# Input loading for the first stage: where the images land, the semaphores that announce them, and the waits around the buffers that held them

A Trainium2 kernel in raw Bass, reviewed for correctness before it was run.

## The reference

~~~python
import numpy as np
import jax
import jax.numpy as jnp
def _softmax(x, axis=-1):
    return jax.nn.softmax(x, axis=axis)
def _gelu(x):
    return jax.nn.gelu(x, approximate=True)
def _silu(x):
    return jax.nn.silu(x)
def _sigmoid(x):
    return jax.nn.sigmoid(x)
def _layernorm(x, axis=-1, eps=1e-05):
    m = jnp.mean(x, axis=axis, keepdims=True)
    v = jnp.var(x, axis=axis, keepdims=True)
    return (x - m) / jnp.sqrt(v + eps)
def _scatter_add(tgt, idx, src, axis=0):
    return tgt.at[idx].add(src)
def _segment_sum(src, seg, n):
    return jax.ops.segment_sum(src, seg, n)
kernel_name = 'mk_conv_seq_d2_conv_nchw256_r2_99af2b'
def setup_inputs(seed: int=0):
    np.random.seed(seed)
    _w = jnp.asarray
    def _rec_inputs():
        import jax
        import jax.numpy as jnp
        _gk = jax.random.key(seed)
        x = -0.0003929 + 0.9999 * jax.random.normal(jax.random.fold_in(_gk, 1), (16, 128, 32, 32), jnp.float32)
        return x
    x = _rec_inputs()
    def _L0_conv_setup():
        import jax, jax.numpy as jnp
        from jax import lax
        import numpy as np
        S = 0.7071067811865476
        def dwt2(x):
            lo = (x[..., 0::2, :] + x[..., 1::2, :]) * S
            hi = (x[..., 0::2, :] - x[..., 1::2, :]) * S
            cA = (lo[..., 0::2] + lo[..., 1::2]) * S
            cV = (lo[..., 0::2] - lo[..., 1::2]) * S
            cH = (hi[..., 0::2] + hi[..., 1::2]) * S
            cD = (hi[..., 0::2] - hi[..., 1::2]) * S
            return (cA, cH, cV, cD)
        def _interleave(e, o, axis):
            s = jnp.stack([e, o], axis=axis)
            shp = list(e.shape)
            shp[axis] = shp[axis] * 2 if axis >= 0 else shp[axis] * 2
            out_shape = list(e.shape)
            out_shape[axis % e.ndim] *= 2
            return s.reshape(out_shape)
        def idwt2(cA, cH, cV, cD):
            lo_e = (cA + cV) * S
            lo_o = (cA - cV) * S
            lo = jnp.stack([lo_e, lo_o], axis=-1).reshape(cA.shape[:-1] + (cA.shape[-1] * 2,))
            hi_e = (cH + cD) * S
            hi_o = (cH - cD) * S
            hi = jnp.stack([hi_e, hi_o], axis=-1).reshape(cH.shape[:-1] + (cH.shape[-1] * 2,))
            r_e = (lo + hi) * S
            r_o = (lo - hi) * S
            B = lo.shape[:-2]
            H2, W = (lo.shape[-2], lo.shape[-1])
            x = jnp.stack([r_e, r_o], axis=-2).reshape(B + (2 * H2, W))
            return x
        def batchnorm_relu(x, gamma, beta, eps=1e-05):
            mean = jnp.mean(x, axis=(0, 2, 3), keepdims=True)
            var = jnp.var(x, axis=(0, 2, 3), keepdims=True)
            xn = (x - mean) * lax.rsqrt(var + eps)
            return jax.nn.relu(xn * gamma[None, :, None, None] + beta[None, :, None, None])
        key = jax.random.key(seed)
        ks = jax.random.split(key, 4)
        return {'x': jax.random.normal(ks[0], (16, 128, 32, 32), dtype=jnp.float32), 'conv_w': jax.random.normal(ks[1], (128, 128), dtype=jnp.float32) * 0.05, 'bn_gamma': jnp.ones((128,), jnp.float32), 'bn_beta': jnp.zeros((128,), jnp.float32), 'convW_w': jax.random.normal(ks[2], (128, 256, 3, 3), dtype=jnp.float32) * 0.02, 'convW_b': jnp.zeros((128,), jnp.float32), 'bnW_gamma': jnp.ones((128,), jnp.float32), 'bnW_beta': jnp.zeros((128,), jnp.float32)}
    _L0_conv_all = _L0_conv_setup()
    _L0_conv_in = {k: v for k, v in _L0_conv_all.items() if k in ('conv_w', 'bn_gamma', 'bn_beta', 'convW_w', 'convW_b', 'bnW_gamma', 'bnW_beta')}
    del _L0_conv_all
    def _L1_conv_setup():
        import jax, jax.numpy as jnp
        import numpy as np
        KSIZE = 3
        def median_blur(x, k):
            pad = (k - 1) // 2
            xp = jnp.pad(x, ((0, 0), (0, 0), (pad, pad), (pad, pad)))
            B, C, H, W = x.shape
            patches = jnp.stack([xp[:, :, i:i + H, j:j + W] for i in range(k) for j in range(k)], axis=-1)
            return jnp.median(patches, axis=-1)
        key = jax.random.key(seed)
        k1, k2, k3 = jax.random.split(key, 3)
        C = 128
        x = jax.random.normal(k1, (16, C, 32, 32), dtype=jnp.float32)
        W = jax.random.normal(k2, (C, C), dtype=jnp.float32) / jnp.sqrt(jnp.float32(C))
        b = jax.random.normal(k3, (C,), dtype=jnp.float32) * 0.01
        return {'x': x, 'W': W, 'b': b}
    _L1_conv_all = _L1_conv_setup()
    _L1_conv_in = {k: v for k, v in _L1_conv_all.items() if k in ('W', 'b')}
    del _L1_conv_all
    return {'x': x, 'L0_conv_conv_w': _L0_conv_in['conv_w'], 'L0_conv_bn_gamma': _L0_conv_in['bn_gamma'], 'L0_conv_bn_beta': _L0_conv_in['bn_beta'], 'L0_conv_convW_w': _L0_conv_in['convW_w'], 'L0_conv_convW_b': _L0_conv_in['convW_b'], 'L0_conv_bnW_gamma': _L0_conv_in['bnW_gamma'], 'L0_conv_bnW_beta': _L0_conv_in['bnW_beta'], 'L1_conv_W': _L1_conv_in['W'], 'L1_conv_b': _L1_conv_in['b']}
def reference(x, L0_conv_conv_w, L0_conv_bn_gamma, L0_conv_bn_beta, L0_conv_convW_w, L0_conv_convW_b, L0_conv_bnW_gamma, L0_conv_bnW_beta, L1_conv_W, L1_conv_b):
    import jax
    import jax.numpy as jnp
    def _L0_conv_ref(x, conv_w, bn_gamma, bn_beta, convW_w, convW_b, bnW_gamma, bnW_beta):
        import jax, jax.numpy as jnp
        from jax import lax
        import numpy as np
        S = 0.7071067811865476
        def dwt2(x):
            lo = (x[..., 0::2, :] + x[..., 1::2, :]) * S
            hi = (x[..., 0::2, :] - x[..., 1::2, :]) * S
            cA = (lo[..., 0::2] + lo[..., 1::2]) * S
            cV = (lo[..., 0::2] - lo[..., 1::2]) * S
            cH = (hi[..., 0::2] + hi[..., 1::2]) * S
            cD = (hi[..., 0::2] - hi[..., 1::2]) * S
            return (cA, cH, cV, cD)
        def _interleave(e, o, axis):
            s = jnp.stack([e, o], axis=axis)
            shp = list(e.shape)
            shp[axis] = shp[axis] * 2 if axis >= 0 else shp[axis] * 2
            out_shape = list(e.shape)
            out_shape[axis % e.ndim] *= 2
            return s.reshape(out_shape)
        def idwt2(cA, cH, cV, cD):
            lo_e = (cA + cV) * S
            lo_o = (cA - cV) * S
            lo = jnp.stack([lo_e, lo_o], axis=-1).reshape(cA.shape[:-1] + (cA.shape[-1] * 2,))
            hi_e = (cH + cD) * S
            hi_o = (cH - cD) * S
            hi = jnp.stack([hi_e, hi_o], axis=-1).reshape(cH.shape[:-1] + (cH.shape[-1] * 2,))
            r_e = (lo + hi) * S
            r_o = (lo - hi) * S
            B = lo.shape[:-2]
            H2, W = (lo.shape[-2], lo.shape[-1])
            x = jnp.stack([r_e, r_o], axis=-2).reshape(B + (2 * H2, W))
            return x
        def batchnorm_relu(x, gamma, beta, eps=1e-05):
            mean = jnp.mean(x, axis=(0, 2, 3), keepdims=True)
            var = jnp.var(x, axis=(0, 2, 3), keepdims=True)
            xn = (x - mean) * lax.rsqrt(var + eps)
            return jax.nn.relu(xn * gamma[None, :, None, None] + beta[None, :, None, None])
        cA, cH, cV, cD = dwt2(x)
        proc = lambda c: batchnorm_relu(jnp.einsum('bchw,oc->bohw', c, conv_w), bn_gamma, bn_beta)
        rimg0 = idwt2(proc(cA), proc(cH), proc(cV), proc(cD))
        a1, h1, v1, d1 = dwt2(x)
        a2, h2, v2, d2 = dwt2(a1)
        a3, h3, v3, d3 = dwt2(a2)
        r3 = idwt2(a3, h3, v3, d3)
        r2 = idwt2(r3, h2, v2, d2)
        rimg1 = idwt2(r2, h1, v1, d1)
        rimg = jnp.concatenate([rimg0, rimg1], axis=1)
        y = lax.conv_general_dilated(rimg, convW_w, window_strides=(1, 1), padding='SAME', dimension_numbers=('NCHW', 'OIHW', 'NCHW'))
        y = y + convW_b[None, :, None, None]
        return batchnorm_relu(y, bnW_gamma, bnW_beta)
    def _L1_conv_ref(x, W, b):
        import jax, jax.numpy as jnp
        import numpy as np
        KSIZE = 3
        def median_blur(x, k):
            pad = (k - 1) // 2
            xp = jnp.pad(x, ((0, 0), (0, 0), (pad, pad), (pad, pad)))
            B, C, H, W = x.shape
            patches = jnp.stack([xp[:, :, i:i + H, j:j + W] for i in range(k) for j in range(k)], axis=-1)
            return jnp.median(patches, axis=-1)
        x_denoised = median_blur(x, KSIZE)
        y = jnp.einsum('bchw,oc->bohw', x_denoised, W) + b[None, :, None, None]
        return x + y
    def _gn(v, G=32, eps=1e-05):
        B_, C_, H_, W_ = v.shape
        g = v.reshape(B_, G, C_ // G, H_, W_)
        m = jnp.mean(g, axis=(2, 3, 4), keepdims=True)
        s = jnp.var(g, axis=(2, 3, 4), keepdims=True)
        return ((g - m) / jnp.sqrt(s + eps)).reshape(v.shape)
    def _ln_c(v, eps=1e-06):
        m = jnp.mean(v, axis=1, keepdims=True)
        s = jnp.var(v, axis=1, keepdims=True)
        return (v - m) / jnp.sqrt(s + eps)
    def _ln_t(v, eps=1e-05):
        m = jnp.mean(v, axis=-1, keepdims=True)
        s = jnp.var(v, axis=-1, keepdims=True)
        return (v - m) / jnp.sqrt(s + eps)
    def _to_tokens(v):
        B_, C_, H_, W_ = v.shape
        return v.reshape(B_, C_, H_ * W_).transpose(0, 2, 1)
    def _from_tokens(t, like):
        B_, C_, H_, W_ = like.shape
        return t.transpose(0, 2, 1).reshape(B_, C_, H_, W_)
    x = _L0_conv_ref(x, L0_conv_conv_w, L0_conv_bn_gamma, L0_conv_bn_beta, L0_conv_convW_w, L0_conv_convW_b, L0_conv_bnW_gamma, L0_conv_bnW_beta)
    x = _L1_conv_ref(x, L1_conv_W, L1_conv_b)
    return x
_drawn_inputs = setup_inputs
def setup_inputs(seed=0):
    import zlib
    import numpy as np
    out = dict(_drawn_inputs(seed))
    spreads = {'L0_conv_bn_gamma': (1.0, 0.2),
     'L0_conv_bn_beta': (0.0, 0.1),
     'L0_conv_convW_b': (0.0, 0.8),
     'L0_conv_bnW_gamma': (1.0, 0.2),
     'L0_conv_bnW_beta': (0.0, 0.1)}
    factors = {'L1_conv_b': 4.446}
    for name, (base, spread) in spreads.items():
        noise = np.random.default_rng([zlib.crc32(name.encode()), seed]).standard_normal(out[name].shape)
        drawn = base * np.exp(spread * noise) if base else spread * noise
        out[name] = jnp.asarray(drawn.astype(out[name].dtype))
    for name, factor in factors.items():
        out[name] = (out[name] * factor).astype(out[name].dtype)
    return out
~~~

## The kernel before

This version passed the check below.

Parts that the change does not touch are left out, as marked.

~~~python
import concourse.bass as bass
from concourse import mybir
from contextlib import ExitStack
def wavelet_conv_median_kernel(nc, x, w1_t, w3_t, w2_t, vectors, out):
    fp32 = mybir.dt.float32
    ALU = mybir.AluOpType
    ACT = mybir.ActivationFunctionType
    IMAGES, CH, H, W = x.shape
    PIX = H * W
    HALF = PIX // 2
    BANDS = 4
    BAND = PIX // BANDS
    DIAG = BANDS - 1
    BANK = 512
    BH, BW = H // 2, W // 2
    KY = KX = 3
    PITCH = W + 1
    COLS = H * PITCH + 1
    ROWS = H + 1
    EPS = 1e-5
    LOW = -1.0e30
    PAIRS = IMAGES // 2
    R_HALF, X_HALF = 0, 1
    WARM_UP, KEEP_WARM = 8, 30
    RING = 8
    FILLS = {n: 1 for n in range(10, 16)}
    PRE = (4, 5)
    BY_DVE = (0, 2)
    BY_POOL = tuple(n for n in range(IMAGES) if n not in BY_DVE)
    SUMMED = (3, 6, 9, 12)
    OWN = [n for n in range(IMAGES) if n not in SUMMED]
    BN3_AT, FINISH_AT = 7, (16, 19, 22, 25, 28, 31, 34, 37, 40)
    HALVED = (0, 1, IMAGES - 2, IMAGES - 1)
    UNITS = [(n, row, rows) for n in range(IMAGES)
             for row, rows in (((0, H // 2), (H // 2, H // 2)) if n in HALVED else ((0, H),))]
    PARTS_ALL = 2 * len(UNITS)
    def last_unit(n):
        return max(u for u, unit in enumerate(UNITS) if unit[0] == n)
    x_img = x.rearrange("n c h w -> c n (h w)")
    out_img = out.rearrange("n c h w -> c n (h w)")
    ctx = ExitStack()
    with ctx:
        def sb(name, shape, dt=fp32):
            return ctx.enter_context(nc.sbuf_tensor(name, shape, dt))
        def sem(name):
            return ctx.enter_context(nc.semaphore(name))
        def at(ap, off, dims):
            return bass.AP(ap.tensor, ap.offset + off, [list(ap.ap[0])] + [list(d) for d in dims])
        y = sb("y", [CH, (IMAGES * ROWS + 1) * W])
        z = sb("z", [CH, IMAGES, PIX])
        raw = [sb(f"raw{k}", [CH, PIX]) for k in range(2)]
        xu03 = [sb(f"xu03_{k}", [CH, PIX]) for k in range(2)]
        ru12 = [sb(f"ru12_{k}", [CH, PIX]) for k in range(2)]
        ru03 = [sb(f"ru03_{k}", [CH, PIX]) for k in range(2)]
        ring = [raw[0], raw[1], ru03[0], ru03[1], ru12[1], ru12[0], xu03[1], xu03[0]]
        assert len(ring) == RING
        UP = BW + 1
        ODD = H * UP
        eo = sb("eo", [CH, 2 * H * UP + 1])
        wt = sb("wt", [CH, 2 * KY * KX * CH])
        v1 = sb("v1", [CH, 2 * KY * CH])
        w1 = sb("w1", [CH, CH])
        w2 = sb("w2", [CH, CH])
        unit = sb("unit", [CH, CH])
        p_kept = [sb(f"p_kept{k}", [CH, BANK]) for k in range(2)]
        sorted_cols = sb("sorted_cols", [CH, 3 * COLS])
        col_lo, col_mid, col_hi = (sorted_cols[:, k * COLS:(k + 1) * COLS] for k in range(3))
        odd_rows = [sorted_cols[:, k * HALF:(k + 1) * HALF] for k in range(2)]
        outer_taps = sorted_cols[:, PIX:PIX + 2 * KY * CH]
        unread = sorted_cols[:, PIX + 2 * KY * CH:PIX + 2 * KY * CH + PIX]
        vec = sb("vec", [CH, 6])
        g1, b1, cb3, g3, b3, cb2 = (vec[:, k:k + 1] for k in range(6))
        stats1 = sb("stats1", [CH, DIAG, PAIRS + 1, 6])
        diag_sum = sb("diag_sum", [CH, PAIRS + 1])
# ... lines 75 to 78 left out
        mv1 = sb("mv1", [CH, BANDS, 2])
        bn1 = sb("bn1", [CH, 6, BANDS])
        half_bn1 = sb("half_bn1", [CH, 2])
        y_sum = sb("y_sum", [CH, PARTS_ALL])
        y_sq = sb("y_sq", [CH, PARTS_ALL])
        neg_shift = sb("neg_shift", [CH, 1])
        sgn = sb("sgn", [CH, 1])
        zeros = sb("zeros", [CH, BANK], mybir.dt.bfloat16)
        abs_g3, neg_abs_g3, signed_b, beta_bias2 = (sb(n, [CH, 1]) for n in ("abs_g3", "neg_abs_g3", "signed_b", "beta_bias2"))
        y_total, sq_total, mean3, off3, neg_off3, sq_eps3, var3, sd3, r3, newton3, scale3, neg_scale3, shift3, shift3_bias2, mid3 = (
            sb(n, [CH, 1]) for n in ("y_total", "sq_total", "mean3", "off3", "neg_off3", "sq_eps3", "var3", "sd3", "r3",
                                     "newton3", "scale3", "neg_scale3", "shift3", "shift3_bias2", "mid3"))
        conv_ps = ctx.enter_context(nc.psum_tensor("conv_ps", [CH, 2, PIX], fp32))
        one_ps = ctx.enter_context(nc.psum_tensor("one_ps", [CH, 2, PIX], fp32))
        tmp1, tmp2 = one_ps[:, 0, :], one_ps[:, 1, :]
        x_in = [sem(f"x_in{k}") for k in range(RING)]
        raw_in = [sem(f"raw_in{k}") for k in range(2)]
        vec_in = sem("vec_in")
        w1_in = sem("w1_in")
        w2_in = sem("w2_in")
        w3_in = [sem(f"w3_in{k}") for k in range(2)]
        pads_set = sem("pads_set")
        w1_halved = sem("w1_halved")
        xu12_by_dve = sem("xu12_by_dve")
        xu12_by_pool = sem("xu12_by_pool")
        z_made = sem("z_made")
        odd_kept = sem("odd_kept")
        bands_made = sem("bands_made")
        diag_summed = sem("diag_summed")
        diag_shift_set = sem("diag_shift_set")
        dve_done = sem("dve_done")
# ... lines 110 to 156 left out
        def slot(n):
            first = n * (ROWS * W) + W
            return y[:, first:first + PIX]
        def zslot(n):
            return z[:, n, :]
        def even_rows(ap):
            return at(ap, 0, [[HALF, 2], [2 * BW, BH], [1, BW]])
        def other_rows(ap):
            return at(ap, BW, [[HALF, 2], [2 * BW, BH], [1, BW]])
        def wait_xu12(engine, n):
            if n in BY_DVE:
                engine.wait_ge(xu12_by_dve, BY_DVE.index(n) + 1)
            else:
                engine.wait_ge(xu12_by_pool, BY_POOL.index(n) + 1)
        def make_xu12(v, n):
            src = ring[n % RING]
            e, o = at(src[:, :], 0, [[2, HALF]]), at(src[:, :], 1, [[2, HALF]])
            v.tensor_tensor(slot(n)[:, 0:HALF], e, o, ALU.add)
            return v.tensor_tensor(slot(n)[:, HALF:PIX], e, o, ALU.subtract)
        def make_ru12(v, n):
            a_v = at(zslot(n), 0, [[HALF, 2], [BW, BH], [1, BW]])
            h_d = at(zslot(n), BAND, [[HALF, 2], [BW, BH], [1, BW]])
            v.tensor_tensor(even_rows(ru12[n % 2][:, :]), a_v, h_d, ALU.add)
            return v.tensor_tensor(other_rows(ru12[n % 2][:, :]), a_v, h_d, ALU.subtract)
        block = ctx.enter_context(nc.Block())
        @block.sync
        def _(sp):
            sp.dma_start(w1[:, :], w1_t).then_inc(w1_in, 16)
            w3_cols = w3_t.rearrange("c t o -> c (t o)")
            for n in range(RING):
                sp.dma_start(ring[n][:, :], x_img[:, n, :]).then_inc(x_in[n], 16)
            sp.dma_start(vec[:, :], vectors).then_inc(vec_in, 16)
            for half in (X_HALF, R_HALF):
                cols = slice(half * KY * KX * CH, (half + 1) * KY * KX * CH)
                sp.dma_start(wt[:, cols], w3_cols[:, cols]).then_inc(w3_in[half], 16)
            for n in range(RING, IMAGES):
                sp.wait_ge(x_in[n - RING], 16)
                wait_xu12(sp, n - RING)
                sp.dma_start(ring[n - RING][:, :], x_img[:, n, :]).then_inc(x_in[n - RING], 16)
            sp.dma_start(w2[:, :], w2_t).then_inc(w2_in, 16)
            for n in range(IMAGES):
                if n < 2:
                    sp.wait_ge(x_in[n], 32)
                    wait_xu12(sp, n + RING)
                else:
                    sp.wait_ge(raw_in[n % 2], 16 * (n // 2))
                    sp.wait_ge(xu03_made, n - 1)
                    sp.wait_ge(x_edges_made, n - 1)
                sp.dma_start(raw[n % 2][:, :], x_img[:, n, :]).then_inc(raw_in[n % 2], 16)
            for n in range(IMAGES - 1):
                if n in SUMMED:
                    sp.wait_ge(out_by_act, SUMMED.index(n) + 1)
                else:
                    sp.wait_ge(out_ready, OWN.index(n) + 1)
                sp.dma_start(out_img[:, n, :], slot(n)).then_inc(out_sent, 16)
            for part in range(2):
                sp.wait_ge(out_ready, len(OWN) + part)
                half = slice(part * HALF, (part + 1) * HALF)
                sp.dma_start(out_img[:, IMAGES - 1, half], slot(IMAGES - 1)[:, half]).then_inc(out_sent, 16)
            sp.wait_ge(out_sent, 16 * (IMAGES + 1))
        @block.gpsimd
        def _(pool):
            G = nc.gpsimd
            G.memset(at(y[:, :], 0, [[ROWS * W, IMAGES + 1], [1, W]]), LOW)
            G.memset(at(eo[:, :], BW, [[UP, H]]), 0.0)
            G.memset(at(eo[:, :], ODD, [[UP, H]]), 0.0).then_inc(pads_set, 1)
            def mix_taps(half, count):
                pool.wait_ge(w3_in[half], 16)
                row = [[KX * CH, KY], [1, CH]]
                left, mid, right = (at(wt[:, :], (half * KY * KX + kx) * CH, row) for kx in range(KX))
                dense = [[CH, KY], [1, CH]]
                outer = at(outer_taps, half * KY * CH, dense)
                G.tensor_tensor(outer, left, right, ALU.add).then_inc(outer_summed, 1)
                pool.wait_ge(outer_summed, count)
                G.tensor_tensor(at(v1[:, :], half * KY * CH, dense), mid, outer, ALU.add).then_inc(v1_mixed, 1)
                pool.wait_ge(v1_mixed, count)
                return G.tensor_tensor(mid, mid, outer, ALU.subtract)
            for n in BY_POOL:
                pool.wait_ge(x_in[n % RING], 16 * (n // RING + 1))
                make_xu12(G, n).then_inc(xu12_by_pool, 1)
                if n == 9:
                    mix_taps(X_HALF, 1).then_inc(x_taps_mixed, 1)
            mix_taps(R_HALF, 2).then_inc(taps_mixed, 1)
            def make_xu03(n):
                k = n % 2
                pool.wait_ge(raw_in[k], 16 * (n // 2 + 1))
                if n < 2:
                    wait_xu12(pool, IMAGES - 1 - n)
                else:
                    pool.wait_ge(y_done, 2 * (last_unit(n - 2) + 1))
                r = raw[k][:, :]
                G.tensor_tensor(at(xu03[k][:, :], 1, [[BW, H], [1, BW - 1]]), at(r, 1, [[W, H], [2, BW - 1]]),
                                at(r, 3, [[W, H], [2, BW - 1]]), ALU.subtract)
                G.tensor_tensor(at(xu03[k][:, :], HALF, [[BW, H], [1, BW - 1]]), at(r, 2, [[W, H], [2, BW - 1]]),
                                at(r, 0, [[W, H], [2, BW - 1]]), ALU.subtract).then_inc(xu03_made, 1)
            def make_ru03(n):
                k = n % 2
                pool.wait_ge(ru12_made, n + 1)
                u1, u2 = (at(ru12[k][:, :], off, [[BW, H], [1, BW]]) for off in (0, HALF))
                even = at(eo[:, :], 0, [[UP, H], [1, BW]])
                right = at(eo[:, :], 1, [[UP, H], [1, BW]])
                left = at(eo[:, :], ODD, [[UP, H], [1, BW]])
                odd = at(eo[:, :], ODD + 1, [[UP, H], [1, BW]])
                if n > 0:
                    pool.wait_ge(ru03_made, n)
                G.tensor_tensor(even, u1, u2, ALU.add)
                G.tensor_tensor(odd, u1, u2, ALU.subtract).then_inc(eo_made, 1)
                pool.wait_ge(eo_made, n + 1)
                if n < 2:
                    wait_xu12(pool, 2 + RING + n)
                else:
                    pool.wait_ge(rows_read, last_unit(n - 2) + 1)
                G.tensor_tensor(at(ru03[k][:, :], 0, [[BW, H], [1, BW]]), left, odd, ALU.subtract)
                G.tensor_tensor(at(ru03[k][:, :], HALF, [[BW, H], [1, BW]]), right, even, ALU.subtract).then_inc(ru03_made, 1)
            pool.wait_ge(pads_set, 1)
            for n in range(2):
                make_xu03(n)
            for n in range(2):
                make_ru03(n)
            for n in range(2, IMAGES):
                if n > 3:
                    pool.wait_ge(mids_read, last_unit(n - 3) + 1)
                pool.wait_ge(bands_normed, n + 1)
                pool.wait_ge(q_done, last_unit(n - 2) + 1)
                pool.wait_ge(ru03_made, n - 1)
                make_ru12(G, n).then_inc(ru12_made, 1)
                make_ru03(n)
                make_xu03(n)
            G.memset(unit[:, :], 1.0).then_inc(ones_set, 1)
            pool.wait_ge(ones_set, 1)
            G.affine_select(out=unit[:, :], in_=unit[:, :], pattern=[[-1, CH]], base=0, channel_multiplier=1,
                            compare_op=ALU.is_equal, fill=0.0).then_inc(unit_made, 1)
            def map_x1(n):
                G.tensor_scalar(slot(n), slot(n), scale3[:, :], shift3_bias2[:, :], ALU.mult, ALU.add).then_inc(x1_by_pool, 1)
            pool.wait_ge(bn3_ready, 1)
            for b in range(2):
                pool.wait_ge(half_normed, b + 1)
                G.memset(at(zslot(0), b * (H - 1) * W, [[W - 1, 2]]), 0.0).then_inc(half_ready, 1)
            map_x1(0)
            for n in range(1, IMAGES):
                pool.wait_ge(med_normed, n)
                G.memset(at(zslot(n), 0, [[(H - 1) * W, 2], [W - 1, 2]]), 0.0).then_inc(med_ready, 1)
                if n in OWN:
                    map_x1(n)
        @block.tensor
        def _(pe):
            def bank(u, b):
                return conv_ps[:, u % 2, b * BANK:(b + 1) * BANK]
            def through_w1(n):
# ... lines 306 to 311 left out
                mm.then_inc(z_made, 1)
            def taps(half, kx, ky):
                if kx is None:
                    return v1[:, (half * KY + ky) * CH:(half * KY + ky + 1) * CH]
                col = (half * KY * KX + ky * KX + kx) * CH
                return wt[:, col:col + CH]
            KY_ORDER = (1, 0, 2)
            def product(u, b, half, kx, plane, ky, start=False, stop=False, onto=False):
                n, row, rows = UNITS[u]
                dy = ky - 1
                r0, r1 = max(row, -dy), min(row + rows, H - dy)
                return nc.tensor.matmul(bank(u, b)[:, (r0 - row) * BW:(r1 - row) * BW], taps(half, kx, ky),
                                        plane[:, (r0 + dy) * BW:(r1 + dy) * BW], start=start, stop=stop, skip_group_check=onto)
            def planes(pair_of_planes):
                return pair_of_planes[:, 0:HALF], pair_of_planes[:, HALF:PIX]
            def pq_of_x(u, b, ky):
                plane = planes(slot(UNITS[u][0]))[b]
                product(u, b, X_HALF, (None, 1)[b], plane, ky, start=ky == KY_ORDER[0])
            def pq_of_r(u, b, done):
                plane = planes(ru12[UNITS[u][0] % 2][:, :])[b]
                onto = UNITS[u][0] in PRE
                for ky in KY_ORDER:
                    mm = product(u, b, R_HALF, (None, 1)[b], plane, ky, stop=ky == KY_ORDER[-1] and not onto, onto=onto)
                mm.then_inc(done, 1)
            def pq(u):
# ... lines 337 to 394 left out
            def mix(n, k):
                if n > 0:
                    pe.wait_ge(med_ready, n)
                for b in range(2):
# ... lines 399 to 402 left out
                    if n in SUMMED:
                        pe.wait_ge(x1_by_act, SUMMED.index(n) + 1)
                        mm = nc.tensor.matmul(conv_ps[:, k, half], unit[:, :], slot(n)[:, half], start=False, stop=True)
                    if b == 1 or n == IMAGES - 1:
                        mm.then_inc(mix_done, 1)
            other = len(UNITS) % 2
            pe.wait_ge(squares_summed, PARTS_ALL - 2)
            for _ in range(KEEP_WARM):
# ... lines 411 to 416 left out
            for n in range(2, IMAGES):
                if n - 2 in SUMMED:
                    pe.wait_ge(out_by_act, SUMMED.index(n - 2) + 1)
                else:
                    pe.wait_ge(out_ready, OWN.index(n - 2) + 1)
                mix(n, n % 2)
        @block.scalar
        def _(act):
            S = nc.scalar
            act.wait_ge(w1_in, 16)
            S.mul(w1[:, :], w1[:, :], 0.5).then_inc(w1_halved, 1)
            def keep_odd(n):
                act.wait_ge(z_made, n + 1)
                if n >= 2:
                    act.wait_ge(bands_made, n - 1)
                S.activation(at(odd_rows[n % 2], 0, [[BAND, 2], [BW, BH], [1, BW]]), other_rows(one_ps[:, n % 2, :]),
                             ACT.Identity).then_inc(odd_kept, 1)
            def diag_sums(src, shape, group, first=False):
                total, squares = (t[:, group:group + 1] for t in (diag_sum, diag_sq))
                if not first:
                    act.wait_ge(diag_summed, 2 * group)
                S.activation(at(unread, 0, shape), src, ACT.Identity, accum_out=total).then_inc(diag_summed, 1)
                if first:
                    act.wait_ge(diag_summed, 1)
                    S.mul(diag_neg_shift[:, :], total, -1.0 / (2 * BAND)).then_inc(diag_shift_set, 1)
                    act.wait_ge(diag_shift_set, 1)
                S.activation(at(unread, HALF, shape), src, ACT.Square, bias=diag_neg_shift[:, :], accum_out=squares).then_inc(diag_summed, 1)
            def pair_diag_sums(p):
                act.wait_ge(bands_made, 2 * p + 2)
                two = z[:, 2 * p:2 * p + 2, :].rearrange("c a q -> c (a q)")
                diag_sums(at(two, DIAG * BAND, [[PIX, 2], [1, BAND]]), [[BAND, 2], [1, BAND]], p, p == 0)
            for n in range(IMAGES):
                keep_odd(n)
                if n == min(FILLS) - 1:
                    act.wait_ge(x_taps_mixed, 1)
                    mid = at(wt[:, :], (X_HALF * KY * KX + 1) * CH, [[KX * CH, KY], [1, CH]])
                    S.mul(v1[:, X_HALF * KY * CH:2 * KY * CH], v1[:, X_HALF * KY * CH:2 * KY * CH], 0.5).then_inc(taps_halved, 1)
                    S.mul(mid, mid, 0.5).then_inc(taps_halved, 1)
                if n >= 3 and n % 2:
                    pair_diag_sums((n - 3) // 2)
            for i in range(2):
                n = IMAGES - 2 + i
                act.wait_ge(bands_made, n + 1)
                diag_sums(z[:, n, DIAG * BAND:PIX], [[1, BAND]], PAIRS - 1 + i)
            def norm_bands(n):
                for b in range(BANDS):
                    band = zslot(n)[:, b * BAND:(b + 1) * BAND]
                    ins = S.activation(band, band, ACT.Relu, bias=bn1[:, 5, b:b + 1], scale=bn1[:, 4, b:b + 1])
                    if n == 0 and b == 1:
                        ins.then_inc(first_pair_normed, 1)
                ins.then_inc(bands_normed, 1)
            def x_edges(n):
                k = n % 2
                act.wait_ge(raw_in[k], 16 * (n // 2 + 1))
                if n < 2:
                    wait_xu12(act, IMAGES - 1 - n)
                else:
                    act.wait_ge(y_done, 2 * (last_unit(n - 2) + 1))
                S.mul(at(xu03[k][:, :], 0, [[HALF + BW - 1, 2], [BW, H]]), at(raw[k][:, :], 1, [[W - 3, 2], [W, H]]),
                      -1.0).then_inc(x_edges_made, 1)
            act.wait_ge(var1_ready, 1)
            S.sqrt(bn1[:, 1, :], bn1[:, 0, :]).then_inc(sd1_ready, 1)
            for n in range(2):
                x_edges(n)
            act.wait_ge(bn1_ready, 1)
            for n in range(2):
                norm_bands(n)
            def keep_p(u):
                cols = UNITS[u][2] * BW
                act.wait_ge(p_done, u + 1)
                if u >= 2:
                    act.wait_ge(seeded, u - 1)
                S.activation(p_kept[u % 2][:, 0:cols], conv_ps[:, u % 2, 0:cols], ACT.Identity).then_inc(p_copied, 1)
            def keep_y(u, b):
                n, row, rows = UNITS[u]
                part, cols = 2 * u + b, rows * BW
                src = conv_ps[:, u % 2, b * BANK:b * BANK + cols]
                act.wait_ge(y_done, part + 1)
                S.activation(at(slot(n), row * W + b, [[2, cols]]), src, ACT.Identity, scale=sgn[:, :],
                             accum_out=y_sum[:, part:part + 1]).then_inc(y_kept, 1)
                if part == 0:
                    act.wait_ge(y_kept, 1)
                    S.mul(neg_shift[:, :], y_sum[:, 0:1], -1.0 / cols).then_inc(shift_set, 1)
                    act.wait_ge(shift_set, 1)
                S.activation(src, src, ACT.Square, bias=neg_shift[:, :], scale=sgn[:, :],
                             accum_out=y_sq[:, part:part + 1]).then_inc(squares_summed, 1)
            act.wait_ge(sgn_ready, 1)
            for u in range(2):
                keep_p(u)
            for i, n in enumerate(PRE):
                act.wait_ge(pre_done, i + 1)
                S.activation(slot(n), one_ps[:, i, :], ACT.Identity).then_inc(pre_kept, 1)
            norm_bands(2)
            def put_early(u, b):
                n = UNITS[u][0]
                act.wait_ge(pre_kept, PRE.index(n) + 1)
                act.wait_ge(squares_summed, 2 * (u - 2) + b + 1)
                S.activation(conv_ps[:, u % 2, b * BANK:(b + 1) * BANK], slot(n)[:, b * BANK:(b + 1) * BANK],
                             ACT.Identity).then_inc(pre_put, 1)
            for u in range(len(UNITS)):
                n, row, rows = UNITS[u]
                for b in range(2):
                    keep_y(u, b)
                    if u + 2 < len(UNITS) and UNITS[u + 2][0] in PRE:
                        put_early(u + 2, b)
                if u + 2 < len(UNITS):
                    keep_p(u + 2)
                if u == last_unit(n):
                    if n + 2 < IMAGES:
                        x_edges(n + 2)
                    if n + 3 < IMAGES:
                        norm_bands(n + 3)
            act.wait_ge(var3_ready, 1)
            S.sqrt(sd3[:, :], var3[:, :]).then_inc(sd3_ready, 1)
            act.wait_ge(bn3_ready, 1)
            act.wait_ge(med_made, 1)
            for b in range(2):
                half = z[:, 0, b * BANK:(b + 1) * BANK]
                S.activation(half, half, ACT.Relu, bias=shift3[:, :], scale=scale3[:, :]).then_inc(half_normed, 1)
            def norm_median(n):
                act.wait_ge(med_made, n + 1)
                S.activation(zslot(n), zslot(n), ACT.Relu, bias=shift3[:, :], scale=scale3[:, :]).then_inc(med_normed, 1)
            for n in range(1, IMAGES):
                norm_median(n)
                if n in SUMMED:
                    S.activation(slot(n), slot(n), ACT.Relu, bias=shift3[:, :], scale=scale3[:, :]).then_inc(x1_by_act, 1)
                if n - 2 in SUMMED:
                    act.wait_ge(mix_done, n - 1)
                    S.activation(slot(n - 2), conv_ps[:, n % 2, :], ACT.Identity, bias=cb2).then_inc(out_by_act, 1)
        @block.vector
        def _(dve):
            count = [0]
            def after(back=0):
                dve.wait_ge(dve_done, count[0] - back)
            def step(ins):
                count[0] += 1
                ins.then_inc(dve_done, 1)
            def chain(*args, op):
                step(op(*args))
                after()
            V = nc.vector
            V.memset(zeros[:, :], 0.0).then_inc(warm, 1)
            def split_x(n):
                dve.wait_ge(x_in[n % RING], 16 * (n // RING + 1))
                make_xu12(V, n).then_inc(xu12_by_dve, 1)
            def bands(n):
                dve.wait_ge(odd_kept, n + 1)
                even = even_rows(one_ps[:, n % 2, :])
                odd = at(odd_rows[n % 2], 0, [[BAND, 2], [BW, BH], [1, BW]])
                V.tensor_tensor(at(zslot(n), 0, [[HALF, 2], [BW, BH], [1, BW]]), even, odd, ALU.add)
                V.tensor_tensor(at(zslot(n), BAND, [[HALF, 2], [BW, BH], [1, BW]]), even, odd, ALU.subtract).then_inc(bands_made, 1)
            def pair_stats(p, b):
                dve.wait_ge(bands_made, 2 * p + 2)
                two = z[:, 2 * p:2 * p + 2, :].rearrange("c a q -> c (a q)")
                step(V.bn_stats(stats1[:, b, p, :], at(two, b * BAND, [[PIX, 2], [1, BAND]])))
            def image_stats(n, group):
                dve.wait_ge(bands_made, n + 1)
                for b in range(DIAG):
                    step(V.bn_stats(stats1[:, b, group, :], z[:, n, b * BAND:(b + 1) * BAND]))
            for n in BY_DVE:
                split_x(n)
            for n in range(IMAGES):
                bands(n)
                if n == 6:
                    dve.wait_ge(vec_in, 16)
                    chain(sgn[:, :], g3, 0.0, None, ALU.is_lt, op=V.tensor_scalar)
                    V.tensor_scalar(sgn[:, :], sgn[:, :], -2.0, 1.0, ALU.mult, ALU.add).then_inc(sgn_ready, 1)
# ... lines 584 to 596 left out
            N1 = IMAGES * BAND
            dve.wait_ge(diag_summed, 2 * (PAIRS + 1))
            step(V.reduce_sum(diag_total[:, :], diag_sum[:, :], axis=mybir.AxisListType.X))
            step(V.reduce_sum(diag_sq_total[:, :], diag_sq[:, :], axis=mybir.AxisListType.X))
# ... lines 601 to 612 left out
            var_eps, sd, rstd, t, scale1, shift1 = (bn1[:, k, :] for k in range(6))
            dve.wait_ge(var1_ready, 1)
            dve.wait_ge(sd1_ready, 1)
            chain(rstd, sd, op=V.reciprocal)
            step(V.tensor_tensor(t, rstd, rstd, ALU.mult))
            after()
            step(V.tensor_tensor(t, t, var_eps, ALU.mult))
            step(V.tensor_scalar(rstd, rstd, half_bn1[:, 0:1], None, ALU.mult))
            after(1)
            chain(t, t, -0.5, 1.5, ALU.mult, ALU.add, op=V.tensor_scalar)
            chain(scale1, rstd, t, ALU.mult, op=V.tensor_tensor)
            chain(t, mv1[:, :, 0], scale1, ALU.mult, op=V.tensor_tensor)
            V.tensor_scalar(shift1, t, -1.0, half_bn1[:, 1:2], ALU.mult, ALU.add).then_inc(bn1_ready, 1)
            dve.wait_ge(taps_mixed, 1)
            for t in (col_lo, col_mid, col_hi):
                step(V.memset(at(t, 0, [[PITCH, H + 1]]), LOW))
            for n in range(2):
                wait_xu12(dve, RING + 5 - n)
            for k, (normed, made) in enumerate(((first_pair_normed, first_sums_made), (bands_normed, ru12_made))):
                dve.wait_ge(normed, 1)
                upper, lower = (at(zslot(0), k * HALF + b * BAND, [[BW, BH], [1, BW]]) for b in range(2))
                rows = ru12[0][:, k * HALF:(k + 1) * HALF]
                V.tensor_tensor(at(rows, 0, [[2 * BW, BH], [1, BW]]), upper, lower, ALU.add)
                V.tensor_tensor(at(rows, BW, [[2 * BW, BH], [1, BW]]), upper, lower, ALU.subtract).then_inc(made, 1)
            dve.wait_ge(bands_normed, 2)
            make_ru12(V, 1).then_inc(ru12_made, 1)
            def seed_even(u):
                cols = UNITS[u][2] * BW
                p_bank, q_bank = (conv_ps[:, u % 2, b * BANK:b * BANK + cols] for b in range(2))
                dve.wait_ge(p_copied, u + 1)
                dve.wait_ge(q_done, u + 1)
                V.tensor_tensor(p_bank, p_kept[u % 2][:, 0:cols], q_bank, ALU.add)
            def seed_odd(u):
                cols = UNITS[u][2] * BW
                q_bank = conv_ps[:, u % 2, BANK:BANK + cols]
                V.tensor_tensor(q_bank, p_kept[u % 2][:, 0:cols], q_bank, ALU.subtract).then_inc(seeded, 1)
            def median(n, kept, pair0=0, pairs=BH, step=step, early=None, late=None):
                r0, nr = 2 * pair0, 2 * pairs
                first = n * (ROWS * W) + r0 * W
                top = y[:, first:first + (nr + 2) * W]
                dve.wait_ge(y_kept, kept)
                even = at(top, W, [[2 * W, pairs], [1, W]])
                odd = at(top, 2 * W, [[2 * W, pairs], [1, W]])
# ... lines 656 to 658 left out
                def twice(off):
                    return at(tmp1, off, [[W, pairs], [0, 2], [1, W]])
                def cols(t):
                    return at(t, r0 * PITCH + 1, [[2 * PITCH, pairs], [PITCH, 2], [1, W]])
                def highs():
                    return at(zslot(n), r0 * W, [[W, nr], [1, W]])
                step(V.tensor_tensor(sorted_rows(0), even, odd, ALU.min))
                V.tensor_tensor(sorted_rows(HALF), even, odd, ALU.max).then_inc(rows_read, 1)
                after()
                step(V.tensor_tensor(cols(col_mid), twice(0), third, ALU.max))
                if n > 0:
                    dve.wait_ge(med_made, n)
                step(V.tensor_tensor(cols(col_lo), twice(0), third, ALU.min))
                dve.wait_ge(rows_read, kept // 2)
                step(V.tensor_tensor(cols(col_hi), twice(HALF), third, ALU.max))
                after(2)
                step(V.tensor_tensor(cols(col_mid), twice(HALF), cols(col_mid), ALU.min))
                def pair(t, k):
                    return at(t, r0 * PITCH + 1 + k, [[PITCH, nr], [2, BW]])
# ... lines 678 to 685 left out
                p1 = at(tmp1, 0, [[BW, nr], [1, BW]])
                p2 = at(tmp1, HALF, [[BW, nr], [1, BW]])
                dense3 = at(tmp2, 0, [[W, nr], [2, BW], [1, 2]])
                dense = at(tmp2, 0, [[W, nr], [1, W]])
# ... lines 690 to 695 left out
                after(1)
                step(V.tensor_tensor(at(zslot(n), r0 * W, [[W, nr], [2, BW], [1, 2]]), both(HALF), outer(col_hi), ALU.min))
                after(1)
                step(V.tensor_tensor(p1, pair(col_mid, 0), pair(col_mid, 1), ALU.min))
# ... lines 700 to 705 left out
                step(V.tensor_tensor(body(col_lo), dense, highs(), ALU.min))
                dve.wait_ge(mids_read, kept // 2)
                step(V.tensor_tensor(padded(col_hi), both(HALF), outer(col_mid), ALU.min))
                after(1)
# ... lines 710 to 727 left out
            EARLY, LATE = {}, {}
# ... lines 729 to 741 left out
            for u in range(2):
                seed_even(u)
                seed_odd(u)
            dve.wait_ge(sgn_ready, 1)
            step(V.tensor_tensor(abs_g3[:, :], g3, sgn[:, :], ALU.mult))
            step(V.tensor_scalar(neg_abs_g3[:, :], g3, sgn[:, :], -1.0, ALU.mult, ALU.mult))
            step(V.tensor_tensor(signed_b[:, :], cb3, sgn[:, :], ALU.mult))
            step(V.tensor_tensor(beta_bias2[:, :], b3, cb2, ALU.add))
            dve.wait_ge(pads_set, 1)
            dve.wait_ge(pre_kept, len(PRE))
            medians(PIECES[:-3])
            def second_batch_norm():
                dve.wait_ge(squares_summed, PARTS_ALL)
                N = IMAGES * PIX
                step(V.reduce_sum(y_total[:, :], y_sum[:, :], axis=mybir.AxisListType.X))
# ... lines 757 to 766 left out
                chain(mid3[:, :], mean3[:, :], signed_b[:, :], signed_b[:, :], ALU.add, ALU.subtract, op=V.tensor_scalar)
                dve.wait_ge(sd3_ready, 1)
                chain(r3[:, :], sd3[:, :], op=V.reciprocal)
                dve.wait_ge(var3_ready, 1)
                chain(newton3[:, :], r3[:, :], r3[:, :], var3[:, :], ALU.mult, ALU.mult, op=V.scalar_tensor_tensor)
                chain(newton3[:, :], newton3[:, :], -0.5, 1.5, ALU.mult, ALU.add, op=V.tensor_scalar)
# ... lines 773 to 777 left out
            def finish(n, first=0, count=PIX, part=0):
                dve.wait_ge(x1_by_pool, OWN.index(n) + 1)
                dve.wait_ge(mix_done, n + 1 + part)
                v = slot(n)[:, first:first + count]
                V.scalar_tensor_tensor(v, v, cb2, conv_ps[:, n % 2, first:first + count], ALU.max, ALU.add).then_inc(out_ready, 1)
# ... lines 783 to 798 left out
def kernel(**inputs):
# ... lines 800 to 816 left out
    aps = [nc.dram_tensor(k, v.shape, mybir.dt.from_np(v.dtype), kind="ExternalInput").ap() for k, v in arrays.items()]
    shape = arrays["x"].shape
    out = nc.dram_tensor("out", shape, mybir.dt.float32, kind="ExternalOutput").ap()
# ... lines 820 to 823 left out
~~~

## The change

The change drops the eight-slot ring that borrowed `raw`, `ru03`, `ru12` and `xu03`, and loads each image straight into its own slot of `z`. All sixteen loads can then be queued at once with no slot to wait for. One semaphore, `x_in`, counts the arrivals at 16 per image, and the consumer of image n waits for `16 * (n + 1)`. The waits that protected the borrowed buffers at their first real use are removed, because those buffers no longer have an earlier user.

~~~diff
--- before.py
+++ after.py
@@ -21,9 +21,8 @@
     LOW = -1.0e30
     PAIRS = IMAGES // 2
     R_HALF, X_HALF = 0, 1
     WARM_UP, KEEP_WARM = 8, 30
-    RING = 8
     FILLS = {n: 1 for n in range(10, 16)}
     PRE = (4, 5)
     BY_DVE = (0, 2)
     BY_POOL = tuple(n for n in range(IMAGES) if n not in BY_DVE)
@@ -51,10 +50,8 @@
         raw = [sb(f"raw{k}", [CH, PIX]) for k in range(2)]
         xu03 = [sb(f"xu03_{k}", [CH, PIX]) for k in range(2)]
         ru12 = [sb(f"ru12_{k}", [CH, PIX]) for k in range(2)]
         ru03 = [sb(f"ru03_{k}", [CH, PIX]) for k in range(2)]
-        ring = [raw[0], raw[1], ru03[0], ru03[1], ru12[1], ru12[0], xu03[1], xu03[0]]
-        assert len(ring) == RING
         UP = BW + 1
         ODD = H * UP
         eo = sb("eo", [CH, 2 * H * UP + 1])
         wt = sb("wt", [CH, 2 * KY * KX * CH])
@@ -90,9 +87,9 @@
                                      "newton3", "scale3", "neg_scale3", "shift3", "shift3_bias2", "mid3"))
         conv_ps = ctx.enter_context(nc.psum_tensor("conv_ps", [CH, 2, PIX], fp32))
         one_ps = ctx.enter_context(nc.psum_tensor("one_ps", [CH, 2, PIX], fp32))
         tmp1, tmp2 = one_ps[:, 0, :], one_ps[:, 1, :]
-        x_in = [sem(f"x_in{k}") for k in range(RING)]
+        x_in = sem("x_in")
         raw_in = [sem(f"raw_in{k}") for k in range(2)]
         vec_in = sem("vec_in")
         w1_in = sem("w1_in")
         w2_in = sem("w2_in")
@@ -168,10 +165,9 @@
                 engine.wait_ge(xu12_by_dve, BY_DVE.index(n) + 1)
             else:
                 engine.wait_ge(xu12_by_pool, BY_POOL.index(n) + 1)
         def make_xu12(v, n):
-            src = ring[n % RING]
-            e, o = at(src[:, :], 0, [[2, HALF]]), at(src[:, :], 1, [[2, HALF]])
+            e, o = at(zslot(n), 0, [[2, HALF]]), at(zslot(n), 1, [[2, HALF]])
             v.tensor_tensor(slot(n)[:, 0:HALF], e, o, ALU.add)
             return v.tensor_tensor(slot(n)[:, HALF:PIX], e, o, ALU.subtract)
         def make_ru12(v, n):
             a_v = at(zslot(n), 0, [[HALF, 2], [BW, BH], [1, BW]])
@@ -182,24 +178,18 @@
         @block.sync
         def _(sp):
             sp.dma_start(w1[:, :], w1_t).then_inc(w1_in, 16)
             w3_cols = w3_t.rearrange("c t o -> c (t o)")
-            for n in range(RING):
-                sp.dma_start(ring[n][:, :], x_img[:, n, :]).then_inc(x_in[n], 16)
-            sp.dma_start(vec[:, :], vectors).then_inc(vec_in, 16)
-            for half in (X_HALF, R_HALF):
-                cols = slice(half * KY * KX * CH, (half + 1) * KY * KX * CH)
-                sp.dma_start(wt[:, cols], w3_cols[:, cols]).then_inc(w3_in[half], 16)
-            for n in range(RING, IMAGES):
-                sp.wait_ge(x_in[n - RING], 16)
-                wait_xu12(sp, n - RING)
-                sp.dma_start(ring[n - RING][:, :], x_img[:, n, :]).then_inc(x_in[n - RING], 16)
+            for n in range(IMAGES):
+                sp.dma_start(zslot(n), x_img[:, n, :]).then_inc(x_in, 16)
+                if n == 7:
+                    sp.dma_start(vec[:, :], vectors).then_inc(vec_in, 16)
+                    for half in (X_HALF, R_HALF):
+                        cols = slice(half * KY * KX * CH, (half + 1) * KY * KX * CH)
+                        sp.dma_start(wt[:, cols], w3_cols[:, cols]).then_inc(w3_in[half], 16)
             sp.dma_start(w2[:, :], w2_t).then_inc(w2_in, 16)
             for n in range(IMAGES):
-                if n < 2:
-                    sp.wait_ge(x_in[n], 32)
-                    wait_xu12(sp, n + RING)
-                else:
+                if n >= 2:
                     sp.wait_ge(raw_in[n % 2], 16 * (n // 2))
                     sp.wait_ge(xu03_made, n - 1)
                     sp.wait_ge(x_edges_made, n - 1)
                 sp.dma_start(raw[n % 2][:, :], x_img[:, n, :]).then_inc(raw_in[n % 2], 16)
@@ -231,19 +221,17 @@
                 G.tensor_tensor(at(v1[:, :], half * KY * CH, dense), mid, outer, ALU.add).then_inc(v1_mixed, 1)
                 pool.wait_ge(v1_mixed, count)
                 return G.tensor_tensor(mid, mid, outer, ALU.subtract)
             for n in BY_POOL:
-                pool.wait_ge(x_in[n % RING], 16 * (n // RING + 1))
+                pool.wait_ge(x_in, 16 * (n + 1))
                 make_xu12(G, n).then_inc(xu12_by_pool, 1)
                 if n == 9:
                     mix_taps(X_HALF, 1).then_inc(x_taps_mixed, 1)
             mix_taps(R_HALF, 2).then_inc(taps_mixed, 1)
             def make_xu03(n):
                 k = n % 2
                 pool.wait_ge(raw_in[k], 16 * (n // 2 + 1))
-                if n < 2:
-                    wait_xu12(pool, IMAGES - 1 - n)
-                else:
+                if n >= 2:
                     pool.wait_ge(y_done, 2 * (last_unit(n - 2) + 1))
                 r = raw[k][:, :]
                 G.tensor_tensor(at(xu03[k][:, :], 1, [[BW, H], [1, BW - 1]]), at(r, 1, [[W, H], [2, BW - 1]]),
                                 at(r, 3, [[W, H], [2, BW - 1]]), ALU.subtract)
@@ -261,11 +249,9 @@
                     pool.wait_ge(ru03_made, n)
                 G.tensor_tensor(even, u1, u2, ALU.add)
                 G.tensor_tensor(odd, u1, u2, ALU.subtract).then_inc(eo_made, 1)
                 pool.wait_ge(eo_made, n + 1)
-                if n < 2:
-                    wait_xu12(pool, 2 + RING + n)
-                else:
+                if n >= 2:
                     pool.wait_ge(rows_read, last_unit(n - 2) + 1)
                 G.tensor_tensor(at(ru03[k][:, :], 0, [[BW, H], [1, BW]]), left, odd, ALU.subtract)
                 G.tensor_tensor(at(ru03[k][:, :], HALF, [[BW, H], [1, BW]]), right, even, ALU.subtract).then_inc(ru03_made, 1)
             pool.wait_ge(pads_set, 1)
@@ -467,11 +453,9 @@
                 ins.then_inc(bands_normed, 1)
             def x_edges(n):
                 k = n % 2
                 act.wait_ge(raw_in[k], 16 * (n // 2 + 1))
-                if n < 2:
-                    wait_xu12(act, IMAGES - 1 - n)
-                else:
+                if n >= 2:
                     act.wait_ge(y_done, 2 * (last_unit(n - 2) + 1))
                 S.mul(at(xu03[k][:, :], 0, [[HALF + BW - 1, 2], [BW, H]]), at(raw[k][:, :], 1, [[W - 3, 2], [W, H]]),
                       -1.0).then_inc(x_edges_made, 1)
             act.wait_ge(var1_ready, 1)
@@ -556,9 +540,9 @@
                 after()
             V = nc.vector
             V.memset(zeros[:, :], 0.0).then_inc(warm, 1)
             def split_x(n):
-                dve.wait_ge(x_in[n % RING], 16 * (n // RING + 1))
+                dve.wait_ge(x_in, 16 * (n + 1))
                 make_xu12(V, n).then_inc(xu12_by_dve, 1)
             def bands(n):
                 dve.wait_ge(odd_kept, n + 1)
                 even = even_rows(one_ps[:, n % 2, :])
@@ -625,10 +609,8 @@
             V.tensor_scalar(shift1, t, -1.0, half_bn1[:, 1:2], ALU.mult, ALU.add).then_inc(bn1_ready, 1)
             dve.wait_ge(taps_mixed, 1)
             for t in (col_lo, col_mid, col_hi):
                 step(V.memset(at(t, 0, [[PITCH, H + 1]]), LOW))
-            for n in range(2):
-                wait_xu12(dve, RING + 5 - n)
             for k, (normed, made) in enumerate(((first_pair_normed, first_sums_made), (bands_normed, ru12_made))):
                 dve.wait_ge(normed, 1)
                 upper, lower = (at(zslot(0), k * HALF + b * BAND, [[BW, BH], [1, BW]]) for b in range(2))
                 rows = ru12[0][:, k * HALF:(k + 1) * HALF]
~~~

## The check

The check is the build for the chip, then a run in the instruction-level simulator with its race detector on. The run must end, and the outputs must be finite and agree with the reference within bounds. The ways it can end:

A. it passes
B. a data race: two accesses to the same memory (SBUF, PSUM or DRAM) that nothing orders, a PSUM bank conflict among them
C. a semaphore race: a wait that different increments can meet, or an increment or clear that is not ordered with a wait and can change what the wait sees
D. deadlock or hang: instructions wait on each other for ever, whether the build finds the cycle, the simulator stops, or the run times out
E. NaN or inf turns up in an output or on the way
F. wrong values: finite, but they differ from the reference by more than the check allows
G. a read of memory that was never written or still holds another tile's data, or an access out of bounds
H. the build refuses the kernel: no space, an operand or instruction that the hardware rules do not allow, or a check of the builder such as low-precision accumulation
I. the chip stops the program with an error

## The review, before the run

**Announcement of the x loads (highest risk).** SP now runs `sp.dma_start(zslot(n), x_img[:, n, :]).then_inc(x_in, 16)` for n = 0..15 with no wait between the trips. The vec and w3 loads sit in the middle but use other semaphores. Up to sixteen transfers that increment `x_in` are therefore in flight together.

The readers take intermediate values. DVE waits for 16 (n = 0) and 48 (n = 2). Pool waits for 32, 64, 80, and so on up to 256. The totals agree: 16 × 16 = 256, and Pool's last wait is 256.

Only that last value proves which transfers have landed. Each image covers 128 partitions, so its load spreads over 16 DMA engines, and each engine adds 1 when its own share lands. The Trainium skill's page "DMA: Bandwidth & Descriptors" says completion is not FIFO per issuing engine. It adds that a threshold on a semaphore shared by transfers in flight can be met by a later transfer's early parts.

With numbers: 10 increments from image 0 and 6 from image 1 give 16. DVE's `dve.wait_ge(x_in, 16 * (n + 1))` then passes for n = 0 while six engines have not yet written their shares of `zslot(0)`. The same holds for Pool at 32 with images 0, 1 and 2. Being issued on one queue does not order the completions.

The old code avoided this. It had one semaphore per ring slot, and SP ran `sp.wait_ge(x_in[n - RING], 16)` before the second load on that semaphore. The remaining code keeps that discipline: `w3_in` has one semaphore per half, and `raw_in[n % 2]` is waited for by SP before each reuse. `out_sent` is shared, but it is waited for only at its full total of `16 * (IMAGES + 1)`, which is sound.

**z reused by the bands.** DMA writes `zslot(n)`, `make_xu12` reads it, and `bands(n)` on DVE overwrites it. `bands` waits for `odd_kept`, ACT waits for `z_made`, and the PE product consumes the xu12 slot. The overwrite is therefore behind the read, given that PE still waits for xu12 as before. For `zslot(0)`, no late DMA write is excluded except through the `x_in` wait, so this order inherits the weakness above.

**Removed waits on the borrowed buffers.**
- `raw`: loads 0 and 1 are its first writes. From n = 2, SP still waits for `raw_in`, `xu03_made` and `x_edges_made`. Safe.
- `xu03`: Pool's interior and ACT's edge columns are first writes on disjoint elements for n < 2. Both wait for `raw_in`. Safe.
- `ru03`: first writes for n < 2; later trips keep `rows_read`. Safe.
- `ru12`: DVE's writes for images 0 and 1 have no predecessor now. Later ones keep `q_done` and `ru03_made`. Safe.
- `sorted_cols`: the column memsets stay behind `taps_mixed`, as before.

**Deadlock.** SP's loads wait for nothing, so every `x_in` threshold is reached. The raw loads start earlier and depend on nothing new.

**Shapes and space.** `zslot(n)` is [128, 1024] and matches `x_img[:, n, :]`. The stride-2 reads at offsets 0 and 1 with count 512 stay inside the slot. No SBUF is added.

**Values.** The arithmetic is unchanged. If the simulator happens to complete the loads in issue order, the numbers match the reference. The fault would then show only in the race detector.

**Least trust:** `x_in = sem("x_in")` with the waits `16 * (n + 1)`.

A 0.20, B 0.10, C 0.65, D 0.01, E 0.01, F 0.01, G 0.01, H 0.01, I 0.00

Forecast: C

## The result

The version failed with a semaphore race.

~~~text
SemaphoreRace: DVE (I-1810) waits for semaphore $100 x_in >= 16, which can be met by SP (I-53) (incremented it to 16) and also by SP (I-60) (incremented it to 128): on hardware the wait may pass after either.
~~~

## The repair

A later version passed the same check. Against the failing version:

~~~diff
--- before.py
+++ after.py
@@ -82,19 +82,19 @@
         sgn = sb("sgn", [CH, 1])
         zeros = sb("zeros", [CH, BANK], mybir.dt.bfloat16)
         abs_g3, neg_abs_g3, signed_b, beta_bias2 = (sb(n, [CH, 1]) for n in ("abs_g3", "neg_abs_g3", "signed_b", "beta_bias2"))
         y_total, sq_total, mean3, off3, neg_off3, sq_eps3, var3, sd3, r3, newton3, scale3, neg_scale3, shift3, shift3_bias2, mid3 = (
             sb(n, [CH, 1]) for n in ("y_total", "sq_total", "mean3", "off3", "neg_off3", "sq_eps3", "var3", "sd3", "r3",
                                      "newton3", "scale3", "neg_scale3", "shift3", "shift3_bias2", "mid3"))
         conv_ps = ctx.enter_context(nc.psum_tensor("conv_ps", [CH, 2, PIX], fp32))
         one_ps = ctx.enter_context(nc.psum_tensor("one_ps", [CH, 2, PIX], fp32))
         tmp1, tmp2 = one_ps[:, 0, :], one_ps[:, 1, :]
-        x_in = sem("x_in")
+        x_in = [sem(f"x_in{n}") for n in range(IMAGES)]
         raw_in = [sem(f"raw_in{k}") for k in range(2)]
         vec_in = sem("vec_in")
         w1_in = sem("w1_in")
         w2_in = sem("w2_in")
         w3_in = [sem(f"w3_in{k}") for k in range(2)]
         pads_set = sem("pads_set")
         w1_halved = sem("w1_halved")
         xu12_by_dve = sem("xu12_by_dve")
         xu12_by_pool = sem("xu12_by_pool")
@@ -174,19 +174,19 @@
             h_d = at(zslot(n), BAND, [[HALF, 2], [BW, BH], [1, BW]])
             v.tensor_tensor(even_rows(ru12[n % 2][:, :]), a_v, h_d, ALU.add)
             return v.tensor_tensor(other_rows(ru12[n % 2][:, :]), a_v, h_d, ALU.subtract)
         block = ctx.enter_context(nc.Block())
         @block.sync
         def _(sp):
             sp.dma_start(w1[:, :], w1_t).then_inc(w1_in, 16)
             w3_cols = w3_t.rearrange("c t o -> c (t o)")
             for n in range(IMAGES):
-                sp.dma_start(zslot(n), x_img[:, n, :]).then_inc(x_in, 16)
+                sp.dma_start(zslot(n), x_img[:, n, :]).then_inc(x_in[n], 16)
                 if n == 7:
                     sp.dma_start(vec[:, :], vectors).then_inc(vec_in, 16)
                     for half in (X_HALF, R_HALF):
                         cols = slice(half * KY * KX * CH, (half + 1) * KY * KX * CH)
                         sp.dma_start(wt[:, cols], w3_cols[:, cols]).then_inc(w3_in[half], 16)
             sp.dma_start(w2[:, :], w2_t).then_inc(w2_in, 16)
             for n in range(IMAGES):
                 if n >= 2:
                     sp.wait_ge(raw_in[n % 2], 16 * (n // 2))
@@ -216,19 +216,19 @@
                 left, mid, right = (at(wt[:, :], (half * KY * KX + kx) * CH, row) for kx in range(KX))
                 dense = [[CH, KY], [1, CH]]
                 outer = at(outer_taps, half * KY * CH, dense)
                 G.tensor_tensor(outer, left, right, ALU.add).then_inc(outer_summed, 1)
                 pool.wait_ge(outer_summed, count)
                 G.tensor_tensor(at(v1[:, :], half * KY * CH, dense), mid, outer, ALU.add).then_inc(v1_mixed, 1)
                 pool.wait_ge(v1_mixed, count)
                 return G.tensor_tensor(mid, mid, outer, ALU.subtract)
             for n in BY_POOL:
-                pool.wait_ge(x_in, 16 * (n + 1))
+                pool.wait_ge(x_in[n], 16)
                 make_xu12(G, n).then_inc(xu12_by_pool, 1)
                 if n == 9:
                     mix_taps(X_HALF, 1).then_inc(x_taps_mixed, 1)
             mix_taps(R_HALF, 2).then_inc(taps_mixed, 1)
             def make_xu03(n):
                 k = n % 2
                 pool.wait_ge(raw_in[k], 16 * (n // 2 + 1))
                 if n >= 2:
                     pool.wait_ge(y_done, 2 * (last_unit(n - 2) + 1))
@@ -535,19 +535,19 @@
             def step(ins):
                 count[0] += 1
                 ins.then_inc(dve_done, 1)
             def chain(*args, op):
                 step(op(*args))
                 after()
             V = nc.vector
             V.memset(zeros[:, :], 0.0).then_inc(warm, 1)
             def split_x(n):
-                dve.wait_ge(x_in, 16 * (n + 1))
+                dve.wait_ge(x_in[n], 16)
                 make_xu12(V, n).then_inc(xu12_by_dve, 1)
             def bands(n):
                 dve.wait_ge(odd_kept, n + 1)
                 even = even_rows(one_ps[:, n % 2, :])
                 odd = at(odd_rows[n % 2], 0, [[BAND, 2], [BW, BH], [1, BW]])
                 V.tensor_tensor(at(zslot(n), 0, [[HALF, 2], [BW, BH], [1, BW]]), even, odd, ALU.add)
                 V.tensor_tensor(at(zslot(n), BAND, [[HALF, 2], [BW, BH], [1, BW]]), even, odd, ALU.subtract).then_inc(bands_made, 1)
             def pair_stats(p, b):
                 dve.wait_ge(bands_made, 2 * p + 2)
~~~

## Why

The fault is the single semaphore `x_in = sem("x_in")`, raised by every load in `sp.dma_start(zslot(n), x_img[:, n, :]).then_inc(x_in, 16)`. SP issues the sixteen loads with no wait on any of them. Consumers then try to pick out one image by an intermediate value, in `dve.wait_ge(x_in, 16 * (n + 1))` and `pool.wait_ge(x_in, 16 * (n + 1))`.

The message can be counted out. `16 * (n + 1)` equals 16 only for n = 0, and `BY_DVE = (0, 2)` gives image 0 to DVE. The reported wait therefore comes from `split_x(0)`.

The increment to 16 is the one in trip n = 0. The increment to 128 = 16 × 8 is the one in trip n = 7, because the vec and w3 loads raise other semaphores. The instruction numbers I-53 and I-60 are seven apart, which agrees with trips 0 to 7.

All eight loads may be in flight while DVE waits. A load raises its semaphore in parts as its engines finish, and nothing orders the completion of load 0 before parts of loads 1 to 7. Sixteen increments may thus come from any mixture of loads, and DVE may read `zslot(0)` before all of it is written. The same reasoning covers every other wait on `x_in` except Pool's last one, for n = 15 at 256, which is the full total. The tool reported only the first case, so the others follow from the code and were not reported.

The previous version did not have this. It had one semaphore per ring slot. A second load on a slot was issued only after `sp.wait_ge(x_in[n - RING], 16)` and `wait_xu12(sp, n - RING)`, so two loads on one semaphore were never in flight together, and the first consumer was already done.

The repair changes four places, and all four are needed together:
- `x_in = [sem(f"x_in{n}") for n in range(IMAGES)]` gives each image its own semaphore.
- `.then_inc(x_in[n], 16)` makes load n its only producer.
- `pool.wait_ge(x_in[n], 16)` and `dve.wait_ge(x_in[n], 16)` wait for that producer's full count.

Each semaphore is raised by one transfer only, so the value 16 can mean only that image n has fully landed. This is a cure rather than a way to quiet the checker. It also leaves all sixteen loads free to be in flight together, whereas an SP wait between loads on one semaphore would take that overlap away (not run).

The rest of the change is untouched by the repair: loading into `zslot(n)`, the removal of `ring`, and the dropped waits before the first use of `raw`, `xu03`, `ru03` and `ru12`. The repaired version passed with all of them, so they are not at fault.

The evidence does not settle why the tool names the increment to 128 rather than the one to 32. It also does not show what values the failing version would have produced.

## On a chip

Yes, it could do harm: `make_xu12` could read parts of an image that have not yet landed and give wrong sums without an error. This rests on the Trainium skill's page "DMA: Bandwidth & Descriptors", which reports stale partitions seen on trn2 when two transfers in flight shared one semaphore. This kernel itself was not run on a chip.

## The review in hindsight

The review named the cause and the letter. The deciding step was to ask what an intermediate value proves: "Only that last value proves which transfers have landed." It then worked one mixture out, ten increments from image 0 and six from image 1, for the same DVE wait that the tool later reported.

It compared the new code with the per-slot semaphores of the old version and with `w3_in` and `raw_in`, which showed that the discipline had been lost in this one place. Its findings that the dropped buffer waits were safe are borne out by the repaired version, which keeps them dropped and passes.

For the old code it named the per-slot semaphores and `sp.wait_ge(x_in[n - RING], 16)`, which kept two loads on one semaphore from being in flight together. The line after that wait, `wait_xu12(sp, n - RING)`, which it did not mention, protected the data: it held the second load back until the consumer had read the slot.

## What to carry to other kernels

When a change merges several DMA semaphores into one, or removes the waits between loads that share one, list which loads can be in flight together. A wait below the full total of those increments does not tell which transfer has landed, even if all were issued from one queue in order. Give each transfer in flight its own semaphore and wait for its full count, or wait on the shared one for the sum of every load that can be issued on it before the wait passes, or have the issuer wait for the earlier load's full count before it issues the next load on that semaphore.
